# Rework of the group-statistics matmuls, the start-up interleaving of the tensor engine, and the storing of the last output steps

A Trainium2 kernel in raw Bass, reviewed for correctness before it was run.

## The reference

~~~python
import numpy as np
import jax
import jax.numpy as jnp
def _softmax(x, axis=-1):
    return jax.nn.softmax(x, axis=axis)
def _gelu(x):
    return jax.nn.gelu(x, approximate=True)
def _silu(x):
    return jax.nn.silu(x)
def _sigmoid(x):
    return jax.nn.sigmoid(x)
def _layernorm(x, axis=-1, eps=1e-05):
    m = jnp.mean(x, axis=axis, keepdims=True)
    v = jnp.var(x, axis=axis, keepdims=True)
    return (x - m) / jnp.sqrt(v + eps)
def _scatter_add(tgt, idx, src, axis=0):
    return tgt.at[idx].add(src)
def _segment_sum(src, seg, n):
    return jax.ops.segment_sum(src, seg, n)
kernel_name = 'mk_conv_preact_d1_conv_nchw2048_r4_e35d4c'
def setup_inputs(seed: int=0):
    np.random.seed(seed)
    _w = jnp.asarray
    def _rec_inputs():
        import jax
        import jax.numpy as jnp
        _gk = jax.random.key(seed)
        x = -0.0004039 + 1 * jax.random.normal(jax.random.fold_in(_gk, 1), (4, 512, 32, 48), jnp.float32)
        return x
    x = _rec_inputs()
    def _L0_conv_setup():
        import jax, jax.numpy as jnp
        import numpy as np
        key = jax.random.key(seed)
        k1, k2, k3 = jax.random.split(key, 3)
        N, C, H, W = (4, 512, 32, 48)
        feature = jax.random.normal(k1, (N, C, H, W), dtype=jnp.float32)
        conv_w = jax.random.normal(k2, (C, C, 1, 9), dtype=jnp.float32) * 0.01
        conv_b = jax.random.normal(k3, (C,), dtype=jnp.float32) * 0.01
        prelu_a = jnp.asarray(0.25, dtype=jnp.float32)
        return {'feature': feature, 'conv_w': conv_w, 'conv_b': conv_b, 'prelu_a': prelu_a}
    _L0_conv_all = _L0_conv_setup()
    _L0_conv_in = {k: v for k, v in _L0_conv_all.items() if k in ('conv_w', 'conv_b', 'prelu_a')}
    del _L0_conv_all
    return {'x': x, 'L0_conv_conv_w': _L0_conv_in['conv_w'], 'L0_conv_conv_b': _L0_conv_in['conv_b'], 'L0_conv_prelu_a': _L0_conv_in['prelu_a']}
def reference(x, L0_conv_conv_w, L0_conv_conv_b, L0_conv_prelu_a):
    import jax
    import jax.numpy as jnp
    def _L0_conv_ref(feature, conv_w, conv_b, prelu_a):
        import jax, jax.numpy as jnp
        import numpy as np
        Wc = conv_w[:, :, 0, 4]
        def step(prev, x_i):
            y = jnp.einsum('oc,nch->noh', Wc, prev) + conv_b[None, :, None]
            y = jnp.where(y >= 0, y, prelu_a * y)
            cur = y + x_i
            return (cur, cur)
        x = jnp.moveaxis(feature, 3, 0)
        _, fwd_rest = jax.lax.scan(step, x[0], x[1:])
        fl = jnp.concatenate([x[0:1], fwd_rest], axis=0)
        _, bwd_rest = jax.lax.scan(step, fl[-1], fl[:-1], reverse=True)
        out = jnp.concatenate([bwd_rest, fl[-1:]], axis=0)
        return jnp.moveaxis(out, 0, 3)
    def _gn(v, G=32, eps=1e-05):
        B_, C_, H_, W_ = v.shape
        g = v.reshape(B_, G, C_ // G, H_, W_)
        m = jnp.mean(g, axis=(2, 3, 4), keepdims=True)
        s = jnp.var(g, axis=(2, 3, 4), keepdims=True)
        return ((g - m) / jnp.sqrt(s + eps)).reshape(v.shape)
    def _ln_c(v, eps=1e-06):
        m = jnp.mean(v, axis=1, keepdims=True)
        s = jnp.var(v, axis=1, keepdims=True)
        return (v - m) / jnp.sqrt(s + eps)
    def _ln_t(v, eps=1e-05):
        m = jnp.mean(v, axis=-1, keepdims=True)
        s = jnp.var(v, axis=-1, keepdims=True)
        return (v - m) / jnp.sqrt(s + eps)
    def _to_tokens(v):
        B_, C_, H_, W_ = v.shape
        return v.reshape(B_, C_, H_ * W_).transpose(0, 2, 1)
    def _from_tokens(t, like):
        B_, C_, H_, W_ = like.shape
        return t.transpose(0, 2, 1).reshape(B_, C_, H_, W_)
    x = x + _L0_conv_ref(_gn(x), L0_conv_conv_w, L0_conv_conv_b, L0_conv_prelu_a)
    return x
_drawn_inputs = setup_inputs
def setup_inputs(seed=0):
    import zlib
    import numpy as np
    out = dict(_drawn_inputs(seed))
    spreads = {}
    factors = {'L0_conv_conv_b': 8.0}
    for name, (base, spread) in spreads.items():
        noise = np.random.default_rng([zlib.crc32(name.encode()), seed]).standard_normal(out[name].shape)
        drawn = base * np.exp(spread * noise) if base else spread * noise
        out[name] = jnp.asarray(drawn.astype(out[name].dtype))
    for name, factor in factors.items():
        out[name] = (out[name] * factor).astype(out[name].dtype)
    return out
~~~

## The kernel before

This version passed the check below.

~~~python
from contextlib import ExitStack
import concourse.bass as bass
from concourse import mybir
ALU = mybir.AluOpType
ACT = mybir.ActivationFunctionType
F32 = mybir.dt.float32
P = 128
GROUP = 16
EPS = 1e-5
UNITS = [(0, 0), (0, 1), (0, 2), (0, 3), (1, 0), (1, 1), (1, 2), (2, 0), (3, 0),
         (2, 1), (3, 1), (2, 2), (3, 2), (1, 3), (2, 3), (3, 3)]
FIRST = [[(0, 0), (1, 0), (2, 0), (0, 1), (0, 2), (0, 3)],
         [(3, 0), (1, 1), (2, 1), (3, 1), (1, 2), (2, 2), (3, 2), (1, 3), (2, 3), (3, 3)]]
ORDER = [("part", 0), ("whole", 0), ("part", 1), ("part", 2), ("whole", 1), ("whole", 2), ("part", 3), ("whole", 3)]
PIECES = {13: [16, 32], 14: [32, 16], 15: [16, 16, 16]}
BY_ACT = {**{b: (0, 32) for b in range(0, 12, 2)}, 13: (0, 16), 14: (32, 48)}
BATCHES = [(0, 0, 4), (1, 0, 4), (2, 0, 4), (3, 0, 3), (3, 3, 4)]
KEEP_UP = {(9, 0): 8, (12, 0): 2, (13, 1): 2, (14, 0): 2, (14, 1): 2, (15, 0): 1}
SPREAD = [32, 32, 32, 32, 64]
EARLY = 8
CHUNK = 4
OWN = 3
LATER = 10
PER_STEP = [3, 3, 2, 2, 2, 2]
def scan_program(nc, x, w, par, out):
    KT, N, _, W, H = x.shape
    COLS = N * H
    FEAT = KT * COLS
    C = KT * P
    FWD = W - 1
    STEPS = 2 * FWD
    NBLK = KT * N
    BLK = W * H
    UNIT = 16
    FULL = UNIT * H
    LAST = len(BATCHES) - 1
    assert KT == 4 and N == 4 and W == 48 and FEAT == FULL
    with ExitStack() as ctx:
        def sb(name, shape):
            return ctx.enter_context(nc.sbuf_tensor(name, shape, F32))
        def sem(name):
            return ctx.enter_context(nc.semaphore(name))
        xin = sb("xin", [P, KT, N, W, H])
        state = sb("state", [P, W, KT, COLS])
        w_t = sb("w_t", [P, KT, C])
        above = sb("above", [P, 2, KT, COLS])
        below = sb("below", [P, 2, KT, COLS])
        same_group = sb("same_group", [P, P])
        params = sb("params", [P, KT + 1])
        centre = sb("centre", [P, P])
        negative = sb("negative", [P, KT + 1])
        minus_half = sb("minus_half", [P, N])
        eps = sb("eps", [P, 1])
        bstat = sb("bstat", [P, NBLK, 10, 3])
        chan = sb("chan", [P, KT, N, 2])
        dev2 = sb("dev2", [P, KT, N])
        var_eps = sb("var_eps", [P, KT, N])
        mean = sb("mean", [P, KT, N])
        rstd = sb("rstd", [P, KT, N])
        psum = ctx.enter_context(nc.psum_tensor("psum", [P, 8, FULL], F32))
        idle = psum[:, 5, 0:P]
        def spread(t, bank, at):
            k, n0, n1 = BATCHES[t]
            return psum[:, bank, at:at + (n1 - n0) * SPREAD[t]].rearrange("p (n r) -> p n r", n=n1 - n0)
        def gmean(t):
            return spread(t, 4, 0)
        def gdev(t):
            return spread(t, 5 if t == LAST else 4, P)
        def gvar(t):
            return spread(t, 7 if t == LAST else 6, 0)
        def pieces(b):
            return PIECES.get(b, [W])
        x_loaded = [[sem(f"x_loaded{b}_{i}") for i in range(len(pieces(b)))] for b in range(NBLK)]
        w_loaded = [sem(f"w_loaded{k}") for k in range(KT)]
        params_loaded = sem("params_loaded")
        negated = sem("negated")
        counts_step = sem("counts_step")
        counts_set = sem("counts_set")
        group_step = sem("group_step")
        group_made = sem("group_made")
        act_step = sem("act_step")
        act_stats = sem("act_stats")
        stats_done = sem("stats_done")
        chan_done = sem("chan_done")
        gmean_done = sem("gmean_done")
        dev_done = sem("dev_done")
        centre_step = sem("centre_step")
        centre_made = sem("centre_made")
        dev2_done = sem("dev2_done")
        gvar_done = sem("gvar_done")
        var_done = sem("var_done")
        last_var_done = sem("last_var_done")
        mean_kept = sem("mean_kept")
        rstd_done = sem("rstd_done")
        centred = sem("centred")
        early_done = sem("early_done")
        first_done = sem("first_done")
        norm_done = sem("norm_done")
        tile_done = sem("tile_done")
        above_done = sem("above_done")
        below_done = sem("below_done")
        part_done = sem("part_done")
        state_ready = sem("state_ready")
        out_ready = sem("out_ready")
        input_added = sem("input_added")
        early_stored = sem("early_stored")
        spare_ready = sem("spare_ready")
        stored = sem("stored")
        SROW, XROW = W * FEAT, NBLK * BLK
        def reg(eng, value, low, high):
            return value if isinstance(value, int) else eng.snap(value, min_val=low, max_val=high)
        def ready(eng, ap):
            eng.lower_ap(ap)
            return ap
        def state_tile(eng, step, o):
            return bass.AP(state, reg(eng, step * FEAT + o * COLS, 0, SROW - COLS), [[SROW, P], [1, COLS]])
        def state_step(eng, step):
            return bass.AP(state, reg(eng, step * FEAT, 0, SROW - FEAT), [[SROW, P], [H, NBLK], [1, H]])
        def xin_step(eng, step):
            return bass.AP(xin, reg(eng, step * H, 0, BLK - H), [[XROW, P], [BLK, NBLK], [1, H]])
        def source(j, forward):
            return j if forward else j * -1 + STEPS
        def target(j, forward):
            return j + 1 if forward else j * -1 + (STEPS - 1)
        def loop(eng, first, last, body):
            n = (last - first) // 2
            if n > 1:
                with eng.Fori(0, n) as turn:
                    for u in range(2):
                        body(turn * 2 + (first + u), (first + u) % 2)
                first += 2 * n
            for j in range(first, last):
                body(j, j % 2)
        def units(b):
            found = []
            begin = 0
            mine = BY_ACT.get(b, (0, 0))
            for i, size in enumerate(pieces(b)):
                w0 = begin
                begin += size
                while w0 < begin:
                    by_act = w0 == mine[0] and mine[1] > 0
                    w1 = mine[1] if by_act else w0 + UNIT
                    assert w1 <= begin
                    found.append((w0, w1, i, by_act))
                    w0 = w1
            return found
        def record(b, i):
            return sum(1 if by_act else 2 for _, _, _, by_act in units(b)[:i])
        def x_part(b, w0, w1):
            return xin[:, b // N, b % N, w0:w1, :].rearrange("p w h -> p (w h)")
        act_blocks = [b for b in range(NBLK) if any(u[3] for u in units(b))]
        spare = state[:, W - 1, :, :]
        block = ctx.enter_context(nc.Block())
        @block.sync
        def _(sp):
            for b in range(NBLK):
                w0 = 0
                for i, size in enumerate(pieces(b)):
                    sp.dma_start(xin[:, b // N, b % N, w0:w0 + size, :],
                                 x[b // N, b % N, :, w0:w0 + size, :]).then_inc(x_loaded[b][i], 16)
                    w0 += size
            for k in range(KT):
                sp.dma_start(w_t[:, k, :], w[k * P:(k + 1) * P, :]).then_inc(w_loaded[k], 16)
            for i in range(FWD - 1):
                step = W - 1 - i
                sp.wait_ge(out_ready, i + 1)
                sp.dma_start(out[step], state[:, step, :, :]).then_inc(early_stored if i == 0 else stored, 16)
            sp.wait_ge(spare_ready, KT)
            sp.dma_start(out[1], spare).then_inc(stored, 16)
            sp.wait_ge(state_ready, 4 * (STEPS - 1) + KT - 1)
            sp.dma_start(out[0, :, 0:KT - 1, :], state[:, 0, 0:KT - 1, :]).then_inc(stored, 16)
            sp.wait_ge(state_ready, 4 * STEPS)
            sp.dma_start(out[0, :, KT - 1, :], state[:, 0, KT - 1, :]).then_inc(stored, 16)
            sp.wait_ge(early_stored, 16)
            sp.wait_ge(stored, 16 * (FWD + 1))
        @block.tensor
        def _(pe):
            def spread_over(t, values):
                k, n0, n1 = BATCHES[t]
                return values[:, k, n0:n1].unsqueeze(2).to_broadcast([P, n1 - n0, SPREAD[t]])
            def group_means(t):
                pe.wait_ge(chan_done, t + 1)
                means = spread_over(t, chan[:, :, :, 0])
                if t < LAST:
                    if t > 0:
                        pe.wait_ge(mean_kept, t)
                    nc.tensor.matmul(gmean(t), same_group[:, :], means, start=True, stop=True)
                nc.tensor.matmul(gdev(t), centre[:, :], means, start=True, stop=True).then_inc(dev_done, 1)
                if 0 < t < LAST:
                    pe.wait_ge(var_done, t)
                nc.tensor.matmul(gvar(t), same_group[:, :], spread_over(t, chan[:, :, :, 1]), start=True, stop=False)
                if t == LAST:
                    pe.wait_ge(mean_kept, t)
                    nc.tensor.matmul(gmean(t), same_group[:, :], means, start=True, stop=True).then_inc(gmean_done, 1)
            def group_variances(t):
                pe.wait_ge(dev2_done, t + 1)
                nc.tensor.matmul(gvar(t), same_group[:, :], spread_over(t, dev2),
                                 start=False, stop=True).then_inc(gvar_done, 1)
            def keep_up(b, i):
                pe.wait_ge(x_loaded[b][i], 16)
                with pe.Fori(0, KEEP_UP[b, i]):
                    for _ in range(2):
                        nc.tensor.matmul(idle, same_group[:, :], same_group[:, :], start=True, stop=True)
            def first_units(units):
                for k, o in units:
                    if o == 0:
                        pe.wait_ge(w_loaded[k], 16)
                        if k < KT - 1:
                            pe.wait_ge(early_done, k * (EARLY // CHUNK) + 1)
                        else:
                            pe.wait_ge(first_done, 1)
                    mm = nc.tensor.matmul(psum[:, o, 0:COLS], w_t[:, k, o * P:(o + 1) * P], state[:, 0, k, :],
                                          start=k == 0, stop=k == KT - 1)
                    if k == KT - 1:
                        mm.then_inc(tile_done, 1)
            pe.wait_ge(group_made, 1)
            pe.wait_ge(centre_made, 1)
            for t in range(2):
                group_means(t)
                group_variances(t)
            keep_up(9, 0)
            group_means(2)
            group_variances(2)
            for b, i in ((12, 0), (13, 1), (14, 0), (14, 1), (15, 0)):
                keep_up(b, i)
            for t in (3, 4):
                group_means(t)
                group_variances(t)
            first_units(FIRST[0])
            first_units(FIRST[1])
            def slot(forward):
                def body(j, par):
                    xs = [ready(pe, state_tile(pe, source(j, forward), k)) for k in range(KT)]
                    before = [reg(pe, j * 4 + (k - 3), 1, 4 * STEPS) for k in range(KT)]
                    seen = set()
                    for k, o in UNITS:
                        if k not in seen:
                            seen.add(k)
                            pe.wait_ge(state_ready, before[k])
                        mm = nc.tensor.matmul(psum[:, 4 * par + o, 0:COLS], w_t[:, k, o * P:(o + 1) * P],
                                              xs[k], start=k == 0, stop=k == 3)
                        if k == 3:
                            mm.then_inc(tile_done, 1)
                return body
            loop(pe, 1, FWD, slot(True))
            loop(pe, FWD, STEPS, slot(False))
        @block.scalar
        def _(act):
            act.dma_start(params[:, :], par[:, :]).then_inc(params_loaded, 16)
            act.wait_ge(counts_set, 4)
            junk = state[:, W - 2:W, :, :].rearrange("p w k c -> p (w k c)")
            def unit_stats(nth):
                b = act_blocks[nth]
                i, (w0, w1, piece, _) = next((i, u) for i, u in enumerate(units(b)) if u[3])
                rec = bstat[:, b, record(b, i), :]
                size = (w1 - w0) * H
                act.wait_ge(x_loaded[b][piece], 16)
                nc.scalar.activation(junk[:, 0:size], x_part(b, w0, w1), ACT.Identity, scale=1.0 / size,
                                     accum_out=rec[:, 1:2]).then_inc(act_step, 1)
                act.wait_ge(act_step, nth + 1)
                nc.scalar.activation(junk[:, 0:size], x_part(b, w0, w1), ACT.Square, scale=-1.0, bias=rec[:, 1:2],
                                     accum_out=rec[:, 2:3]).then_inc(act_stats, 1)
                act.wait_ge(act_stats, nth + 1)
            def group_values(t):
                k, n0, n1 = BATCHES[t]
                act.wait_ge(dev_done, t + 1)
                nc.scalar.activation(dev2[:, k, n0:n1], gdev(t)[:, :, 0], ACT.Square).then_inc(dev2_done, 1)
                nc.scalar.activation(mean[:, k, n0:n1], gmean(t)[:, :, 0], ACT.Identity).then_inc(mean_kept, 1)
                act.wait_ge(gvar_done, t + 1)
                nc.scalar.activation(var_eps[:, k, n0:n1], gvar(t)[:, :, 0], ACT.Identity,
                                     bias=eps[:, 0:1]).then_inc(var_done, 1)
            unit_stats(0)
            act.wait_ge(params_loaded, 16)
            nc.scalar.mul(negative[:, :], params[:, :], -1.0).then_inc(negated, 1)
            unit_stats(1)
            unit_stats(2)
            group_values(0)
            unit_stats(3)
            unit_stats(4)
            group_values(1)
            unit_stats(5)
            group_values(2)
            unit_stats(6)
            unit_stats(7)
            group_values(3)
            act.wait_ge(negated, 1)
            def body(j, par):
                nth = [reg(act, j * 4 + (o + 1), 1, 4 * STEPS) for o in range(KT)]
                for o in range(KT):
                    act.wait_ge(tile_done, nth[o])
                    z = psum[:, 4 * par + o, 0:COLS]
                    nc.scalar.activation(above[:, par, o, :], z, ACT.Relu, bias=params[:, o:o + 1],
                                         scale=1.0).then_inc(above_done, 1)
                    nc.scalar.activation(below[:, par, o, :], z, ACT.Relu, bias=negative[:, o:o + 1],
                                         scale=-1.0).then_inc(below_done, 1)
            loop(act, 0, STEPS, body)
        @block.vector
        def _(dve):
            def unit_stats(b, i):
                w0, w1, piece, _ = units(b)[i]
                dve.wait_ge(x_loaded[b][piece], 16)
                return nc.vector.bn_stats(bstat[:, b, record(b, i):record(b, i) + 2, :].rearrange("p r v -> p (r v)"),
                                          x_part(b, w0, w1))
            def block_stats(b):
                for i, u in enumerate(units(b)):
                    if not u[3]:
                        last = unit_stats(b, i)
                last.then_inc(stats_done, 1)
            def channel_stats(b):
                dve.wait_ge(stats_done, b + 1)
                if b in act_blocks:
                    dve.wait_ge(act_stats, act_blocks.index(b) + 1)
                used = record(b, len(units(b)))
                return nc.vector.bn_aggr(chan[:, b // N, b % N, :],
                                         bstat[:, b, 0:used, :].rearrange("p r v -> p (r v)"))
            def normalise(n, k, w0, w1):
                return nc.vector.tensor_scalar(
                    state[:, w0:w1, k, n * H:(n + 1) * H], xin[:, k, n, w0:w1, :],
                    mean[:, k, n:n + 1], rstd[:, k, n:n + 1], ALU.subtract, ALU.mult)
            dve.wait_ge(counts_set, 4)
            for b in range(NBLK - 2):
                block_stats(b)
                if b % N != 0:
                    channel_stats(b - 1)
                if b % N == N - 1:
                    channel_stats(b).then_inc(chan_done, 1)
            b = NBLK - 1
            block_stats(b - 1)
            channel_stats(b - 2)
            unit_stats(b, 0)
            unit_stats(b, 1)
            channel_stats(b - 1).then_inc(chan_done, 1)
            unit_stats(b, 2).then_inc(stats_done, 1)
            channel_stats(b).then_inc(chan_done, 1)
            k, n = KT - 1, N - 1
            dve.wait_ge(dev_done, LAST + 1)
            nc.vector.tensor_scalar(dev2[:, k, n:N], gdev(LAST)[:, :, 0], gdev(LAST)[:, :, 0], None,
                                    ALU.mult).then_inc(dev2_done, 1)
            dve.wait_ge(gmean_done, 1)
            nc.vector.tensor_copy(mean[:, k, n:N], gmean(LAST)[:, :, 0]).then_inc(mean_kept, 1)
            dve.wait_ge(gvar_done, LAST + 1)
            nc.vector.tensor_scalar(var_eps[:, k, n:N], gvar(LAST)[:, :, 0], EPS, None,
                                    ALU.add).then_inc(last_var_done, 1)
            dve.wait_ge(mean_kept, LAST + 1)
            dve.wait_ge(rstd_done, LAST)
            for m in range(n):
                normalise(m, k, 0, OWN)
            dve.wait_ge(rstd_done, LAST + 1)
            normalise(n, k, 0, OWN).then_inc(first_done, 1)
            def slot(forward):
                def body(j, par):
                    sts = [ready(dve, state_tile(dve, target(j, forward), o)) for o in range(KT)]
                    nth = [reg(dve, j * 4 + (o + 1), 1, 4 * STEPS) for o in range(KT)]
                    def part(o):
                        dve.wait_ge(above_done, nth[o])
                        nc.vector.tensor_tensor(sts[o], above[:, par, o, :], sts[o], ALU.add).then_inc(part_done, 1)
                    def whole(o):
                        dve.wait_ge(part_done, nth[o])
                        dve.wait_ge(below_done, nth[o])
                        nc.vector.scalar_tensor_tensor(sts[o], below[:, par, o, :], negative[:, KT:KT + 1], sts[o],
                                                       ALU.mult, ALU.add).then_inc(state_ready, 1)
                    for what, o in ORDER:
                        (part if what == "part" else whole)(o)
                return body
            later = [(n, k, w0, w0 + LATER) for w0 in range(EARLY, W, LATER) for k in range(KT) for n in range(N)]
            assert (W - EARLY) % LATER == 0
            per_step = list(PER_STEP)
            while sum(per_step) < len(later):
                per_step.append(2)
            beside = len(per_step)
            def normalise_more(first, last):
                for q, (n, k, w0, w1) in enumerate(later[first:last]):
                    ins = normalise(n, k, w0, w1)
                    if (first + q + 1) % NBLK == 0:
                        ins.then_inc(norm_done, 1)
            dve.wait_ge(first_done, 1)
            dve.wait_ge(early_done, (KT - 1) * (EARLY // CHUNK))
            dve.wait_ge(negated, 1)
            for j in range(beside):
                if j + 1 == OWN:
                    dve.wait_ge(early_done, (KT - 1) * (EARLY // CHUNK) + 1)
                if j + 1 >= EARLY and (j + 1 - EARLY) % LATER == 0:
                    chunks = 1 + (j + 1 - EARLY) // LATER
                    assert sum(per_step[:j]) >= chunks * NBLK, "normalised too late"
                    dve.wait_ge(norm_done, chunks)
                slot(True)(j, j % 2)
                normalise_more(sum(per_step[:j]), sum(per_step[:j + 1]))
            dve.wait_ge(norm_done, len(later) // NBLK)
            loop(dve, beside, FWD, slot(True))
            def add_input(step):
                place = ready(dve, state_step(dve, step))
                return nc.vector.tensor_tensor(place, place, ready(dve, xin_step(dve, step)), ALU.add)
            def slot_out(j, par):
                slot(False)(j, par)
                add_input(source(j, False)).then_inc(out_ready, 1)
            add_input(0).then_inc(input_added, 1)
            dve.wait_ge(input_added, 1)
            loop(dve, FWD, STEPS - 1, slot_out)
            slot(False)(STEPS - 1, (STEPS - 1) % 2)
        @block.gpsimd
        def _(pool):
            nc.gpsimd.memset(bstat[:, :, :, :], float(FULL)).then_inc(counts_step, 1)
            pool.wait_ge(counts_step, 1)
            nc.gpsimd.memset(bstat[:, 0:12:2, 0, 0:1], float(2 * FULL)).then_inc(counts_set, 2)
            nc.gpsimd.memset(minus_half[:, :], -0.5).then_inc(counts_set, 1)
            nc.gpsimd.memset(eps[:, :], EPS).then_inc(counts_set, 1)
            groups = same_group[:, :].rearrange("p (a b) -> p a b", b=GROUP)
            nc.gpsimd.memset(same_group[:, :], 1.0 / GROUP).then_inc(group_step, 1)
            pool.wait_ge(group_step, 1)
            nc.gpsimd.affine_select(out=groups, in_=groups, compare_op=ALU.is_ge, fill=0.0, base=0,
                                    pattern=[[-GROUP, P // GROUP], [0, GROUP]],
                                    channel_multiplier=1).then_inc(group_step, 1)
            pool.wait_ge(group_step, 2)
            nc.gpsimd.affine_select(out=groups, in_=groups, compare_op=ALU.is_ge, fill=0.0, base=GROUP - 1,
                                    pattern=[[GROUP, P // GROUP], [0, GROUP]],
                                    channel_multiplier=-1).then_inc(group_made, 1)
            pool.wait_ge(group_made, 1)
            nc.gpsimd.tensor_scalar(centre[:, :], same_group[:, :], -1.0, None, ALU.mult).then_inc(centre_step, 1)
            pool.wait_ge(centre_step, 1)
            nc.gpsimd.affine_select(out=centre[:, :], in_=centre[:, :], compare_op=ALU.not_equal,
                                    fill=1.0 - 1.0 / GROUP, base=0, pattern=[[-1, P]],
                                    channel_multiplier=1).then_inc(centre_made, 1)
            pool.wait_ge(counts_set, 4)
            def scale(t):
                k, n0, n1 = BATCHES[t]
                pool.wait_ge(*((last_var_done, 1) if t == LAST else (var_done, t + 1)))
                nc.gpsimd.tensor_tensor(rstd[:, k, n0:n1], var_eps[:, k, n0:n1], minus_half[:, n0:n1],
                                        ALU.pow).then_inc(rstd_done, 1)
            def normalise(k, w0, w1, nth):
                steps = slice(w0, w1)
                to = state[:, steps, k, :].rearrange("p w (n h) -> p w n h", n=N)
                means, rstds = (v[:, k, :].unsqueeze(1).unsqueeze(3).to_broadcast([P, w1 - w0, N, H]) for v in (mean, rstd))
                nc.gpsimd.tensor_tensor(to, xin[:, k, :, steps, :].rearrange("p n w h -> p w n h"), means,
                                        ALU.subtract).then_inc(centred, 1)
                pool.wait_ge(centred, nth)
                nc.gpsimd.tensor_tensor(to, to, rstds, ALU.mult).then_inc(early_done, 1)
            nth = 0
            for t in range(KT - 1):
                scale(t)
                pool.wait_ge(mean_kept, t + 1)
                pool.wait_ge(rstd_done, t + 1)
                for c in range(EARLY // CHUNK):
                    nth += 1
                    normalise(t, c * CHUNK, (c + 1) * CHUNK, nth)
            scale(LAST - 1)
            scale(LAST)
            pool.wait_ge(mean_kept, LAST + 1)
            pool.wait_ge(rstd_done, LAST + 1)
            normalise(KT - 1, OWN, EARLY, nth + 1)
            pool.wait_ge(early_stored, 16)
            for o in range(KT):
                pool.wait_ge(state_ready, 4 * (STEPS - 2) + o + 1)
                nc.gpsimd.tensor_tensor(spare[:, o, :].rearrange("p (n h) -> p n h", n=N),
                                        state[:, 1, o, :].rearrange("p (n h) -> p n h", n=N),
                                        xin[:, o, :, 1, :], ALU.add).then_inc(spare_ready, 1)
def kernel(**inputs):
    import numpy as np
    import concourse.bacc as bacc
    from concourse.bass_utils import run_bass_kernel_spmd
    x = np.asarray(inputs["x"])
    N, C, H, W = x.shape
    KT = C // P
    taps = np.asarray(inputs["L0_conv_conv_w"])
    bias = np.asarray(inputs["L0_conv_conv_b"]).reshape(KT, P).T
    slope = np.broadcast_to(np.asarray(inputs["L0_conv_prelu_a"]).reshape(1, 1), (P, 1))
    arrays = {
        "in_x": x.reshape(N, KT, P, H, W).transpose(1, 0, 2, 4, 3),
        "in_w": taps[:, :, 0, taps.shape[3] // 2].T,
        "in_par": np.concatenate([bias, slope], axis=1),
    }
    arrays = {name: np.ascontiguousarray(a) for name, a in arrays.items()}
    nc = bacc.Bacc("TRN2", target_bir_lowering=False, num_devices=1, dynamic_dma_scratch_size=1024)
    aps = [nc.dram_tensor(name, a.shape, mybir.dt.from_np(a.dtype), kind="ExternalInput").ap()
           for name, a in arrays.items()]
    out = nc.dram_tensor("out_y", (W, P, KT, N * H), F32, kind="ExternalOutput").ap()
    scan_program(nc, *aps, out)
    r = run_bass_kernel_spmd(nc, [arrays], core_ids=[0])
    y = r.results[0]["out_y"].reshape(W, P, KT, N, H)
    return np.ascontiguousarray(y.transpose(3, 2, 1, 4, 0).reshape(N, C, H, W))
~~~

## The change

The change shortens the head and tail of the recurrent scan. Group means and group variances now come from one matmul over both channel statistics, and the first scan matmuls are slotted between the last two statistics batches. The vector engine takes over the early steps of the last channel tile. At the end, the outputs of steps 3, 2 and 1 are added into state slots whose stores have finished, so the scan need not wait for an in-place add, and the last step uses its own unit and update order.

~~~diff
--- before.py
+++ after.py
@@ -8,21 +8,27 @@
 GROUP = 16
 EPS = 1e-5
 UNITS = [(0, 0), (0, 1), (0, 2), (0, 3), (1, 0), (1, 1), (1, 2), (2, 0), (3, 0),
          (2, 1), (3, 1), (2, 2), (3, 2), (1, 3), (2, 3), (3, 3)]
-FIRST = [[(0, 0), (1, 0), (2, 0), (0, 1), (0, 2), (0, 3)],
-         [(3, 0), (1, 1), (2, 1), (3, 1), (1, 2), (2, 2), (3, 2), (1, 3), (2, 3), (3, 3)]]
+LAST_UNITS = [(0, 0), (0, 1), (1, 0), (1, 1), (2, 0), (2, 1), (3, 0), (3, 1),
+              (0, 2), (1, 2), (2, 2), (3, 2), (0, 3), (1, 3), (2, 3), (3, 3)]
+FIRST = [[(0, 0)], [(0, 1)],
+         [(1, 0), (0, 2), (0, 3), (1, 1), (2, 0), (1, 2), (2, 1),
+          (3, 0), (3, 1), (2, 2), (3, 2), (1, 3), (2, 3), (3, 3)]]
 ORDER = [("part", 0), ("whole", 0), ("part", 1), ("part", 2), ("whole", 1), ("whole", 2), ("part", 3), ("whole", 3)]
 PIECES = {13: [16, 32], 14: [32, 16], 15: [16, 16, 16]}
 BY_ACT = {**{b: (0, 32) for b in range(0, 12, 2)}, 13: (0, 16), 14: (32, 48)}
+LAST_ORDER = [(what, o) for o in range(4) for what in ("part", "whole")]
 BATCHES = [(0, 0, 4), (1, 0, 4), (2, 0, 4), (3, 0, 3), (3, 3, 4)]
-KEEP_UP = {(9, 0): 8, (12, 0): 2, (13, 1): 2, (14, 0): 2, (14, 1): 2, (15, 0): 1}
-SPREAD = [32, 32, 32, 32, 64]
+KEEP_UP = {(9, 0): 8, (12, 0): 2, (13, 1): 2, (14, 0): 2, (14, 1): 2}
+SPREAD = [16, 16, 16, 32, 64]
 EARLY = 8
 CHUNK = 4
+APART = 3
 OWN = 3
 LATER = 10
-PER_STEP = [3, 3, 2, 2, 2, 2]
+AHEAD = 2
+PER_STEP = [3, 3, 3, 3, 2, 2, 2]
 def scan_program(nc, x, w, par, out):
     KT, N, _, W, H = x.shape
     COLS = N * H
     FEAT = KT * COLS
@@ -60,15 +66,18 @@
         psum = ctx.enter_context(nc.psum_tensor("psum", [P, 8, FULL], F32))
         idle = psum[:, 5, 0:P]
         def spread(t, bank, at):
             k, n0, n1 = BATCHES[t]
-            return psum[:, bank, at:at + (n1 - n0) * SPREAD[t]].rearrange("p (n r) -> p n r", n=n1 - n0)
+            size = (n1 - n0) * SPREAD[t]
+            return psum[:, bank, at:at + 2 * size].rearrange("p (v n r) -> p v n r", v=2, n=n1 - n0)
+        def gsums(t):
+            return spread(t, 7 if t == LAST else 6, 0)
         def gmean(t):
-            return spread(t, 4, 0)
+            return gsums(t)[:, 0]
+        def gvar(t):
+            return gsums(t)[:, 1]
         def gdev(t):
-            return spread(t, 5 if t == LAST else 4, P)
-        def gvar(t):
-            return spread(t, 7 if t == LAST else 6, 0)
+            return spread(t, 5 if t == LAST else 4, P)[:, 0]
         def pieces(b):
             return PIECES.get(b, [W])
         x_loaded = [[sem(f"x_loaded{b}_{i}") for i in range(len(pieces(b)))] for b in range(NBLK)]
         w_loaded = [sem(f"w_loaded{k}") for k in range(KT)]
@@ -81,13 +90,13 @@
         act_step = sem("act_step")
         act_stats = sem("act_stats")
         stats_done = sem("stats_done")
         chan_done = sem("chan_done")
-        gmean_done = sem("gmean_done")
         dev_done = sem("dev_done")
         centre_step = sem("centre_step")
         centre_made = sem("centre_made")
         dev2_done = sem("dev2_done")
+        last_dev2_done = sem("last_dev2_done")
         gvar_done = sem("gvar_done")
         var_done = sem("var_done")
         last_var_done = sem("last_var_done")
         mean_kept = sem("mean_kept")
@@ -103,9 +112,8 @@
         state_ready = sem("state_ready")
         out_ready = sem("out_ready")
         input_added = sem("input_added")
         early_stored = sem("early_stored")
-        spare_ready = sem("spare_ready")
         stored = sem("stored")
         SROW, XROW = W * FEAT, NBLK * BLK
         def reg(eng, value, low, high):
             return value if isinstance(value, int) else eng.snap(value, min_val=low, max_val=high)
@@ -149,9 +157,9 @@
             return sum(1 if by_act else 2 for _, _, _, by_act in units(b)[:i])
         def x_part(b, w0, w1):
             return xin[:, b // N, b % N, w0:w1, :].rearrange("p w h -> p (w h)")
         act_blocks = [b for b in range(NBLK) if any(u[3] for u in units(b))]
-        spare = state[:, W - 1, :, :]
+        free = {step: state[:, W - step, :, :] for step in range(1, APART + 1)}
         block = ctx.enter_context(nc.Block())
         @block.sync
         def _(sp):
             for b in range(NBLK):
@@ -161,41 +169,37 @@
                                  x[b // N, b % N, :, w0:w0 + size, :]).then_inc(x_loaded[b][i], 16)
                     w0 += size
             for k in range(KT):
                 sp.dma_start(w_t[:, k, :], w[k * P:(k + 1) * P, :]).then_inc(w_loaded[k], 16)
-            for i in range(FWD - 1):
+            for i in range(FWD):
                 step = W - 1 - i
                 sp.wait_ge(out_ready, i + 1)
-                sp.dma_start(out[step], state[:, step, :, :]).then_inc(early_stored if i == 0 else stored, 16)
-            sp.wait_ge(spare_ready, KT)
-            sp.dma_start(out[1], spare).then_inc(stored, 16)
+                sp.dma_start(out[step], free[step] if step in free else state[:, step, :, :]).then_inc(
+                    early_stored if i < APART else stored, 16)
             sp.wait_ge(state_ready, 4 * (STEPS - 1) + KT - 1)
             sp.dma_start(out[0, :, 0:KT - 1, :], state[:, 0, 0:KT - 1, :]).then_inc(stored, 16)
             sp.wait_ge(state_ready, 4 * STEPS)
             sp.dma_start(out[0, :, KT - 1, :], state[:, 0, KT - 1, :]).then_inc(stored, 16)
-            sp.wait_ge(early_stored, 16)
-            sp.wait_ge(stored, 16 * (FWD + 1))
+            sp.wait_ge(early_stored, 16 * APART)
+            sp.wait_ge(stored, 16 * (FWD - APART + 2))
         @block.tensor
         def _(pe):
             def spread_over(t, values):
                 k, n0, n1 = BATCHES[t]
                 return values[:, k, n0:n1].unsqueeze(2).to_broadcast([P, n1 - n0, SPREAD[t]])
-            def group_means(t):
+            def group_deviations(t):
                 pe.wait_ge(chan_done, t + 1)
-                means = spread_over(t, chan[:, :, :, 0])
-                if t < LAST:
-                    if t > 0:
-                        pe.wait_ge(mean_kept, t)
-                    nc.tensor.matmul(gmean(t), same_group[:, :], means, start=True, stop=True)
-                nc.tensor.matmul(gdev(t), centre[:, :], means, start=True, stop=True).then_inc(dev_done, 1)
+                nc.tensor.matmul(gdev(t), centre[:, :], spread_over(t, chan[:, :, :, 0]),
+                                 start=True, stop=True).then_inc(dev_done, 1)
+            def group_sums(t):
+                k, n0, n1 = BATCHES[t]
                 if 0 < t < LAST:
                     pe.wait_ge(var_done, t)
-                nc.tensor.matmul(gvar(t), same_group[:, :], spread_over(t, chan[:, :, :, 1]), start=True, stop=False)
-                if t == LAST:
-                    pe.wait_ge(mean_kept, t)
-                    nc.tensor.matmul(gmean(t), same_group[:, :], means, start=True, stop=True).then_inc(gmean_done, 1)
+                both = chan[:, k, n0:n1, :].rearrange("p n v -> p v n").unsqueeze(3)
+                nc.tensor.matmul(gsums(t), same_group[:, :], both.to_broadcast([P, 2, n1 - n0, SPREAD[t]]),
+                                 start=True, stop=False)
             def group_variances(t):
-                pe.wait_ge(dev2_done, t + 1)
+                pe.wait_ge(*((last_dev2_done, 1) if t == LAST else (dev2_done, t + 1)))
                 nc.tensor.matmul(gvar(t), same_group[:, :], spread_over(t, dev2),
                                  start=False, stop=True).then_inc(gvar_done, 1)
             def keep_up(b, i):
                 pe.wait_ge(x_loaded[b][i], 16)
@@ -216,26 +220,32 @@
                         mm.then_inc(tile_done, 1)
             pe.wait_ge(group_made, 1)
             pe.wait_ge(centre_made, 1)
             for t in range(2):
-                group_means(t)
+                group_deviations(t)
+                group_sums(t)
                 group_variances(t)
             keep_up(9, 0)
-            group_means(2)
+            group_deviations(2)
+            group_sums(2)
             group_variances(2)
-            for b, i in ((12, 0), (13, 1), (14, 0), (14, 1), (15, 0)):
+            for b, i in ((12, 0), (13, 1), (14, 0), (14, 1)):
                 keep_up(b, i)
-            for t in (3, 4):
-                group_means(t)
-                group_variances(t)
+            group_deviations(3)
+            group_sums(3)
             first_units(FIRST[0])
+            group_deviations(4)
+            group_variances(3)
+            group_sums(4)
             first_units(FIRST[1])
-            def slot(forward):
+            group_variances(4)
+            first_units(FIRST[2])
+            def slot(forward, units=UNITS):
                 def body(j, par):
                     xs = [ready(pe, state_tile(pe, source(j, forward), k)) for k in range(KT)]
                     before = [reg(pe, j * 4 + (k - 3), 1, 4 * STEPS) for k in range(KT)]
                     seen = set()
-                    for k, o in UNITS:
+                    for k, o in units:
                         if k not in seen:
                             seen.add(k)
                             pe.wait_ge(state_ready, before[k])
                         mm = nc.tensor.matmul(psum[:, 4 * par + o, 0:COLS], w_t[:, k, o * P:(o + 1) * P],
@@ -243,9 +253,10 @@
                         if k == 3:
                             mm.then_inc(tile_done, 1)
                 return body
             loop(pe, 1, FWD, slot(True))
-            loop(pe, FWD, STEPS, slot(False))
+            loop(pe, FWD, STEPS - 1, slot(False))
+            slot(False, LAST_UNITS)(STEPS - 1, (STEPS - 1) % 2)
         @block.scalar
         def _(act):
             act.dma_start(params[:, :], par[:, :]).then_inc(params_loaded, 16)
             act.wait_ge(counts_set, 4)
@@ -265,12 +276,12 @@
             def group_values(t):
                 k, n0, n1 = BATCHES[t]
                 act.wait_ge(dev_done, t + 1)
                 nc.scalar.activation(dev2[:, k, n0:n1], gdev(t)[:, :, 0], ACT.Square).then_inc(dev2_done, 1)
-                nc.scalar.activation(mean[:, k, n0:n1], gmean(t)[:, :, 0], ACT.Identity).then_inc(mean_kept, 1)
                 act.wait_ge(gvar_done, t + 1)
                 nc.scalar.activation(var_eps[:, k, n0:n1], gvar(t)[:, :, 0], ACT.Identity,
                                      bias=eps[:, 0:1]).then_inc(var_done, 1)
+                nc.scalar.activation(mean[:, k, n0:n1], gmean(t)[:, :, 0], ACT.Identity).then_inc(mean_kept, 1)
             unit_stats(0)
             act.wait_ge(params_loaded, 16)
             nc.scalar.mul(negative[:, :], params[:, :], -1.0).then_inc(negated, 1)
             unit_stats(1)
@@ -279,10 +290,10 @@
             unit_stats(3)
             unit_stats(4)
             group_values(1)
             unit_stats(5)
+            unit_stats(6)
             group_values(2)
-            unit_stats(6)
             unit_stats(7)
             group_values(3)
             act.wait_ge(negated, 1)
             def body(j, par):
@@ -335,21 +346,20 @@
             channel_stats(b).then_inc(chan_done, 1)
             k, n = KT - 1, N - 1
             dve.wait_ge(dev_done, LAST + 1)
             nc.vector.tensor_scalar(dev2[:, k, n:N], gdev(LAST)[:, :, 0], gdev(LAST)[:, :, 0], None,
-                                    ALU.mult).then_inc(dev2_done, 1)
-            dve.wait_ge(gmean_done, 1)
-            nc.vector.tensor_copy(mean[:, k, n:N], gmean(LAST)[:, :, 0]).then_inc(mean_kept, 1)
+                                    ALU.mult).then_inc(last_dev2_done, 1)
             dve.wait_ge(gvar_done, LAST + 1)
             nc.vector.tensor_scalar(var_eps[:, k, n:N], gvar(LAST)[:, :, 0], EPS, None,
                                     ALU.add).then_inc(last_var_done, 1)
+            nc.vector.tensor_copy(mean[:, k, n:N], gmean(LAST)[:, :, 0]).then_inc(mean_kept, 1)
             dve.wait_ge(mean_kept, LAST + 1)
             dve.wait_ge(rstd_done, LAST)
             for m in range(n):
                 normalise(m, k, 0, OWN)
             dve.wait_ge(rstd_done, LAST + 1)
             normalise(n, k, 0, OWN).then_inc(first_done, 1)
-            def slot(forward):
+            def slot(forward, order=ORDER):
                 def body(j, par):
                     sts = [ready(dve, state_tile(dve, target(j, forward), o)) for o in range(KT)]
                     nth = [reg(dve, j * 4 + (o + 1), 1, 4 * STEPS) for o in range(KT)]
                     def part(o):
@@ -359,46 +369,60 @@
                         dve.wait_ge(part_done, nth[o])
                         dve.wait_ge(below_done, nth[o])
                         nc.vector.scalar_tensor_tensor(sts[o], below[:, par, o, :], negative[:, KT:KT + 1], sts[o],
                                                        ALU.mult, ALU.add).then_inc(state_ready, 1)
-                    for what, o in ORDER:
+                    for what, o in order:
                         (part if what == "part" else whole)(o)
                 return body
-            later = [(n, k, w0, w0 + LATER) for w0 in range(EARLY, W, LATER) for k in range(KT) for n in range(N)]
+            later = [(n, KT - 1, OWN, EARLY) for n in range(N)]
+            later += [(n, k, w0, w0 + LATER) for w0 in range(EARLY, W, LATER) for k in range(KT) for n in range(N)]
             assert (W - EARLY) % LATER == 0
-            per_step = list(PER_STEP)
-            while sum(per_step) < len(later):
-                per_step.append(2)
-            beside = len(per_step)
+            done = [AHEAD]
+            for j in range(len(later)):
+                if done[-1] < len(later):
+                    done.append(done[-1] + (PER_STEP[j] if j < len(PER_STEP) else 2))
+            beside = len(done) - 1
             def normalise_more(first, last):
                 for q, (n, k, w0, w1) in enumerate(later[first:last]):
                     ins = normalise(n, k, w0, w1)
-                    if (first + q + 1) % NBLK == 0:
+                    if first + q == N - 1 or first + q >= N and (first + q + 1 - N) % NBLK == 0:
                         ins.then_inc(norm_done, 1)
+            normalise_more(0, AHEAD)
             dve.wait_ge(first_done, 1)
             dve.wait_ge(early_done, (KT - 1) * (EARLY // CHUNK))
             dve.wait_ge(negated, 1)
             for j in range(beside):
                 if j + 1 == OWN:
-                    dve.wait_ge(early_done, (KT - 1) * (EARLY // CHUNK) + 1)
+                    assert done[j] >= N, "normalised too late"
+                    dve.wait_ge(norm_done, 1)
                 if j + 1 >= EARLY and (j + 1 - EARLY) % LATER == 0:
                     chunks = 1 + (j + 1 - EARLY) // LATER
-                    assert sum(per_step[:j]) >= chunks * NBLK, "normalised too late"
-                    dve.wait_ge(norm_done, chunks)
+                    assert done[j] >= N + chunks * NBLK, "normalised too late"
+                    dve.wait_ge(norm_done, 1 + chunks)
                 slot(True)(j, j % 2)
-                normalise_more(sum(per_step[:j]), sum(per_step[:j + 1]))
-            dve.wait_ge(norm_done, len(later) // NBLK)
+                normalise_more(done[j], done[j + 1])
+            dve.wait_ge(norm_done, 1 + (len(later) - N) // NBLK)
             loop(dve, beside, FWD, slot(True))
             def add_input(step):
                 place = ready(dve, state_step(dve, step))
                 return nc.vector.tensor_tensor(place, place, ready(dve, xin_step(dve, step)), ALU.add)
             def slot_out(j, par):
                 slot(False)(j, par)
                 add_input(source(j, False)).then_inc(out_ready, 1)
+            def add_apart(step):
+                nc.vector.tensor_tensor(free[step].rearrange("p k (n h) -> p (k n) h", n=N), state_step(dve, step),
+                                        xin_step(dve, step), ALU.add).then_inc(out_ready, 1)
             add_input(0).then_inc(input_added, 1)
             dve.wait_ge(input_added, 1)
-            loop(dve, FWD, STEPS - 1, slot_out)
-            slot(False)(STEPS - 1, (STEPS - 1) % 2)
+            loop(dve, FWD, STEPS - APART, slot_out)
+            dve.wait_ge(early_stored, 16 * APART)
+            dve.wait_ge(state_ready, 4 * (STEPS - APART))
+            add_apart(APART)
+            for j in range(STEPS - APART, STEPS - 1):
+                slot(False)(j, j % 2)
+                dve.wait_ge(state_ready, 4 * (j + 1))
+                add_apart(target(j, False))
+            slot(False, LAST_ORDER)(STEPS - 1, (STEPS - 1) % 2)
         @block.gpsimd
         def _(pool):
             nc.gpsimd.memset(bstat[:, :, :, :], float(FULL)).then_inc(counts_step, 1)
             pool.wait_ge(counts_step, 1)
@@ -426,35 +450,31 @@
                 k, n0, n1 = BATCHES[t]
                 pool.wait_ge(*((last_var_done, 1) if t == LAST else (var_done, t + 1)))
                 nc.gpsimd.tensor_tensor(rstd[:, k, n0:n1], var_eps[:, k, n0:n1], minus_half[:, n0:n1],
                                         ALU.pow).then_inc(rstd_done, 1)
-            def normalise(k, w0, w1, nth):
-                steps = slice(w0, w1)
-                to = state[:, steps, k, :].rearrange("p w (n h) -> p w n h", n=N)
-                means, rstds = (v[:, k, :].unsqueeze(1).unsqueeze(3).to_broadcast([P, w1 - w0, N, H]) for v in (mean, rstd))
-                nc.gpsimd.tensor_tensor(to, xin[:, k, :, steps, :].rearrange("p n w h -> p w n h"), means,
-                                        ALU.subtract).then_inc(centred, 1)
+            def early(values, k, w0, w1):
+                return values[:, k, :].unsqueeze(1).unsqueeze(3).to_broadcast([P, w1 - w0, N, H])
+            def place(k, w0, w1):
+                return state[:, w0:w1, k, :].rearrange("p w (n h) -> p w n h", n=N)
+            def subtract(k, w0, w1):
+                nc.gpsimd.tensor_tensor(place(k, w0, w1), xin[:, k, :, w0:w1, :].rearrange("p n w h -> p w n h"),
+                                        early(mean, k, w0, w1), ALU.subtract).then_inc(centred, 1)
+            def multiply(k, w0, w1, nth):
                 pool.wait_ge(centred, nth)
-                nc.gpsimd.tensor_tensor(to, to, rstds, ALU.mult).then_inc(early_done, 1)
+                nc.gpsimd.tensor_tensor(place(k, w0, w1), place(k, w0, w1), early(rstd, k, w0, w1),
+                                        ALU.mult).then_inc(early_done, 1)
             nth = 0
             for t in range(KT - 1):
                 scale(t)
                 pool.wait_ge(mean_kept, t + 1)
                 pool.wait_ge(rstd_done, t + 1)
                 for c in range(EARLY // CHUNK):
+                    subtract(t, c * CHUNK, (c + 1) * CHUNK)
                     nth += 1
-                    normalise(t, c * CHUNK, (c + 1) * CHUNK, nth)
-            scale(LAST - 1)
-            scale(LAST)
-            pool.wait_ge(mean_kept, LAST + 1)
-            pool.wait_ge(rstd_done, LAST + 1)
-            normalise(KT - 1, OWN, EARLY, nth + 1)
-            pool.wait_ge(early_stored, 16)
-            for o in range(KT):
-                pool.wait_ge(state_ready, 4 * (STEPS - 2) + o + 1)
-                nc.gpsimd.tensor_tensor(spare[:, o, :].rearrange("p (n h) -> p n h", n=N),
-                                        state[:, 1, o, :].rearrange("p (n h) -> p n h", n=N),
-                                        xin[:, o, :, 1, :], ALU.add).then_inc(spare_ready, 1)
+                    if (t, c) == (KT - 2, EARLY // CHUNK - 1):
+                        scale(LAST - 1)
+                        scale(LAST)
+                    multiply(t, c * CHUNK, (c + 1) * CHUNK, nth)
 def kernel(**inputs):
     import numpy as np
     import concourse.bacc as bacc
     from concourse.bass_utils import run_bass_kernel_spmd
~~~

## The check

The check is the build for the chip, then a run in the instruction-level simulator with its race detector on. The run must end, and the outputs must be finite and agree with the reference within bounds. The ways it can end:

A. it passes
B. a data race: two accesses to the same memory (SBUF, PSUM or DRAM) that nothing orders, a PSUM bank conflict among them
C. a semaphore race: a wait that different increments can meet, or an increment or clear that is not ordered with a wait and can change what the wait sees
D. deadlock or hang: instructions wait on each other for ever, whether the build finds the cycle, the simulator stops, or the run times out
E. NaN or inf turns up in an output or on the way
F. wrong values: finite, but they differ from the reference by more than the check allows
G. a read of memory that was never written or still holds another tile's data, or an access out of bounds
H. the build refuses the kernel: no space, an operand or instruction that the hardware rules do not allow, or a check of the builder such as low-precision accumulation
I. the chip stops the program with an error

## The review, before the run

**PSUM bank 6 reuse (least trusted place).** `gmean` and `gvar` now share bank 6 for t = 0..3. ACT reads `gvar`, increments `var_done`, and only then reads `gmean`. PE guards the next overwrite with `pe.wait_ge(var_done, t)` alone, which does not cover the `mean` read. The order must come from elsewhere, and it does:
- t=1: `chan_done` 2 follows `channel_stats(6)`, which waits for `act_stats` 4. That is `unit_stats(3)`, after `group_values(0)` on ACT.
- t=2: `channel_stats(10)` waits for `act_stats` 6, `unit_stats(5)`, after `group_values(1)`.
- t=3: `channel_stats(14)` waits for `act_stats` 8, `unit_stats(7)`, after `group_values(2)`.

Each `group_deviations(t)` waits for that `chan_done` first, so every `mean` read is ordered before the overwrite.

**Other banks.**
- Bank 4: PE has waited for `dev2_done` t before writing `gdev(t)`.
- Bank 5: no `keep_up` follows `group_deviations(4)`.
- Bank 7 is used by t=4 only, and DVE reads it after `gvar_done` 5.
- ACT reads `gmean(3)` after `gvar_done` 4, so `group_variances(3)` cannot collide with that read.
- Scan step 1 writes banks 4–7 after `state_ready` 1, which implies those reads are over.

**Accumulation.** `group_sums` starts with 2·size columns (128, 192 or 128). `group_variances` adds to the second half with `start=False`, whose written-bits are set. Nothing else starts in that bank between the two. The moving operand has three free dimensions, [2, n, r], matching the output.

**`mean_kept`.** ACT's fourth increment and DVE's increment are now unordered. No wait asks for 4. Pool waits for 1..3, and DVE's increment follows ACT's third because DVE has passed `act_stats` 8. DVE waits for 5, which needs all of them. `dev2_done` had an ambiguous wait for 4, and `last_dev2_done` removes it.

**Deadlock at the start.** `FIRST[0]` needs `early_done` 1, from pool t=0. `FIRST[1]` adds no wait. `group_variances(4)` precedes `FIRST[2]`, whose (2, 0) needs `early_done` 5, incremented before pool blocks in `scale(LAST)`. The sixth `early_done` follows `last_var_done`, which needs nothing later from pool. The three lists hold all 16 units, with k ascending for each o.

**Normalising.** `done` runs 2, 5, 8, 11, 14, 16, 18, 20, then by 2 to 68, so `beside` is 31. `norm_done` rises at indices 3, 19, 35, 51 and 67, five in all. At j=2, `done` is 8 ≥ 4. At j=7 it is 20 ≥ 20, at j=17 it is 40 ≥ 36, at j=27 it is 60 ≥ 52. The wait after the loop is for 5.

Pool's `multiply` on k=2, steps 4–8, can overlap `normalise_more(0, AHEAD)` on k=3, steps 3–8. Their address ranges interleave but share no element, so only a detector that compares bounding ranges would object.

**Tail.** The DVE loop runs j=47..90, 44 trips in 22 pairs, for steps 47..4. `add_apart(3)`, `(2)` and `(1)` bring `out_ready` to 47, and SP waits for 1..47. They write state slots 45, 46 and 47 after `early_stored` 48, the full total of the three DMAs that read those slots. Each `add_apart` waits for `state_ready` 364, 368 or 372 before reading its step. PE still reads unmodified state 3, 2 and 1. `stored` gets 44 + 2 = 46 DMAs, and SP waits for 16·46.

PE runs j=47..92 in 23 pairs, then j=93. `LAST_UNITS` finishes tiles in order 0..3, and `LAST_ORDER` keeps `part_done` and `state_ready` in the order of their waits.

**Layouts and numerics.** `free[step]` viewed as (k n) h matches `state_step` and `xin_step`, block k·N+n. The statistics are algebraically unchanged. No reference to `gmean_done`, `spare` or `spare_ready` remains.

Chances: A 78, B 9, C 5, D 2, E 1, F 2, G 1, H 2, I 0.

Forecast: A

## The result

The version passed the check. It also gave the right result on a Trainium2 chip.

## An earlier try

An earlier version of this change failed with a semaphore race:

~~~text
SemaphoreRace: DVE (I-778) increments semaphore 137:dev2_done from 4 to 5 and is not ordered after PE (I-257)'s wait for it >= 4, which can be met by Activation (I-606) (incremented it to 4) and also by this update: on hardware the wait may pass after either.
~~~

From that version to this one:

~~~diff
--- before.py
+++ after.py
@@ -95,6 +95,7 @@
         centre_step = sem("centre_step")
         centre_made = sem("centre_made")
         dev2_done = sem("dev2_done")
+        last_dev2_done = sem("last_dev2_done")
         gvar_done = sem("gvar_done")
         var_done = sem("var_done")
         last_var_done = sem("last_var_done")
@@ -197,7 +198,7 @@
                 nc.tensor.matmul(gsums(t), same_group[:, :], both.to_broadcast([P, 2, n1 - n0, SPREAD[t]]),
                                  start=True, stop=False)
             def group_variances(t):
-                pe.wait_ge(dev2_done, t + 1)
+                pe.wait_ge(*((last_dev2_done, 1) if t == LAST else (dev2_done, t + 1)))
                 nc.tensor.matmul(gvar(t), same_group[:, :], spread_over(t, dev2),
                                  start=False, stop=True).then_inc(gvar_done, 1)
             def keep_up(b, i):
@@ -346,7 +347,7 @@
             k, n = KT - 1, N - 1
             dve.wait_ge(dev_done, LAST + 1)
             nc.vector.tensor_scalar(dev2[:, k, n:N], gdev(LAST)[:, :, 0], gdev(LAST)[:, :, 0], None,
-                                    ALU.mult).then_inc(dev2_done, 1)
+                                    ALU.mult).then_inc(last_dev2_done, 1)
             dve.wait_ge(gvar_done, LAST + 1)
             nc.vector.tensor_scalar(var_eps[:, k, n:N], gvar(LAST)[:, :, 0], EPS, None,
                                     ALU.add).then_inc(last_var_done, 1)
~~~

## Why

The earlier try decides one place: the increment that DVE makes for the last statistics batch.

**`dev2_done`.** Before the change, PE ran `group_variances(3)` with its wait for 4 before the matmul of batch 4 that raises `dev_done` to 5. DVE waits for that 5, so its increment of `dev2_done` came after PE's wait. The change puts `group_deviations(4)` ahead of `group_variances(3)`. DVE can now finish its square while ACT has not finished its fourth. With one shared semaphore, ACT's three plus DVE's one could reach 4, and PE could read `dev2[:, 3, 0:3]` before ACT wrote it.

The earlier try was refused for this: DVE's increment "is not ordered after PE (I-257)'s wait for it >= 4". The repair gives DVE its own semaphore: `pe.wait_ge(*((last_dev2_done, 1) if t == LAST else (dev2_done, t + 1)))`. Each wait now has one engine that can meet it.

**`mean_kept`.** ACT and DVE still share this one. No wait asks for 4. Pool asks for 1, 2 and 3. DVE increments only after `act_stats` 8, and ACT runs `unit_stats(7)` after the third `mean_kept`. DVE's wait for 5 needs every increment.

**Bank 6.** ACT raises `var_done` and then reads `gmean(t)` from the same bank. `pe.wait_ge(var_done, t)` does not cover that read; `pe.wait_ge(chan_done, t + 1)` does. `chan_done` 2, 3 and 4 follow waits for `act_stats` 4, 6 and 8. Those come from `unit_stats(3)`, `(5)` and `(7)`, each after the previous `group_values`. Moving `unit_stats(7)` ahead of `group_values(2)`, as `unit_stats(6)` was moved, would remove that order for t=3 (not run).

**Open accumulations.** Batch 3's group in bank 6 stays open while PE issues `FIRST[0]` in bank 0 and `group_deviations(4)` in bank 5. Batch 4's group in bank 7 stays open while `FIRST[1]` runs in bank 1 and `group_variances(3)`, already done, is no concern. The Trainium skill's PSUM page says a starting matmul clears the written-bits of its whole bank in the quadrants it writes. On a chip, by that page, a starting matmul placed in the open group's own bank during its span, over all partitions but outside the `gvar` columns, would make the later `start=False` matmul overwrite instead of add (not run).

**PE against DVE at the start.** `group_variances(4)` precedes `FIRST[2]`, which holds every k=3 unit. The first of them, (3, 0), waits for `first_done`, which DVE raises only after `gvar_done` 5, and the others follow it. A k=3, o=0 unit before `group_variances(4)` would hang both engines (not run).

**Normalising in time.** `done` is 8 at j=2 against 4 needed, and exactly 20 at j=7 against 20. One count less in `PER_STEP` would trip "normalised too late" at the build (not run).

**Tail.** Slots 47, 46 and 45 are overwritten only after `dve.wait_ge(early_stored, 16 * APART)`, the full total of the three stores that read them. `out_ready` reaches 44 + 3 = 47, and `stored` counts 44 + 2 = 46 stores.

A passing run does not isolate these places. Only the separate `last_dev2_done` was missing in a run, the earlier try; the rest stands on counting through the code.

## On a chip

The version also gave the right result on a Trainium2 chip, so nothing about plain values is left open for that run. A single chip result does not show every timing: the Trainium skill's PSUM page describes a collision as two engines accessing one bank and quadrant at the same time, which a given run may happen to miss, so the bank 6 order rests on the semaphore chain in the code.

## The review in hindsight

The forecast was right. The place it trusted least was the reuse of bank 6: the review saw that `pe.wait_ge(var_done, t)` "does not cover the `mean` read" and then found the cover in `chan_done` through `act_stats` 4, 6 and 8, batch by batch. It treated `mean_kept`, the semaphore still shared by two engines, in the same way and closed it by the values actually waited for.

One remark is loose. It says "`dev2_done` had an ambiguous wait for 4, and `last_dev2_done` removes it." In the kernel before the change that wait was not ambiguous, because PE raised `dev_done` to 5 only after it. The new order of `group_deviations(4)` and `group_variances(3)` makes the ambiguity, as the earlier try shows. Saying so would have tied the new semaphore to the interleaving that needs it.

## What to carry to other kernels

When work for a later batch is moved ahead of a wait for an earlier one, look at every semaphore that two engines increment. If the later batch's engine can now increment before the earlier engine does, a count no longer says whose work is done; a semaphore for each engine was the repair here. Where a semaphore stays shared, check for each wait on it which increments can meet that count, whether those that could be confused are ordered, and whether the count is the full total.
